# A change to a kernel

A Trainium2 kernel in raw Bass. Each change is traced through the code before it is run; then its result is given, and at the end why.

## The inputs

From the reference program:

~~~python
kernel_name = 'mk_adj_preln_d2_adj_r2_c76716'
_drawn_inputs = setup_inputs
def setup_inputs(seed: int=0):
    np.random.seed(seed)
    _w = jnp.asarray
    def _rec_inputs():
        import jax
        import jax.numpy as jnp
        _gk = jax.random.key(seed)
        x = -0.000929 + 1 * jax.random.normal(jax.random.fold_in(_gk, 1), (4096, 128), jnp.float32)
        _a = jax.random.bernoulli(jax.random.fold_in(_gk, 2), 0.00195312, (4096, 4096))
        _a = jnp.logical_or(_a, jnp.swapaxes(_a, -1, -2))
        _a = jnp.logical_or(_a, jnp.eye(4096, dtype=bool))
        adj = _a.astype(jnp.int32)
        return (x, adj)
    x, adj = _rec_inputs()
    def _L0_gnn_setup():
        import jax, jax.numpy as jnp
        import numpy as np
        from jax import lax
        N = 4096
        D = 128
        CHUNK = 128
        key = jax.random.key(seed)
        k1, k2 = jax.random.split(key)
        x = jax.random.normal(k1, (N, D), dtype=jnp.float32)
        adj = jax.random.randint(k2, (N, N), 0, 2, dtype=jnp.int32)
        return {'x': x, 'adj': adj}
    _L0_gnn_all = _L0_gnn_setup()
    _L0_gnn_in = {k: v for k, v in _L0_gnn_all.items() if k in ()}
    del _L0_gnn_all
    def _L1_gnn_setup():
        import jax, jax.numpy as jnp
        import numpy as np
        N = 4096
        D_IN = 128
        D_OUT = 128
        ALPHA = 0.2
        NEG = -9000000000000000.0
        key = jax.random.key(seed)
        k1, k2, k3, k4 = jax.random.split(key, 4)
        input = jax.random.normal(k1, (N, D_IN), dtype=jnp.float32)
        adj = jax.random.randint(k2, (N, N), 0, 2, dtype=jnp.int32)
        lim_w = 1.414 * np.sqrt(6.0 / (D_IN + D_OUT))
        W = jax.random.uniform(k3, (D_IN, D_OUT), jnp.float32, -lim_w, lim_w)
        lim_a = 1.414 * np.sqrt(6.0 / (2 * D_OUT + 1))
        a = jax.random.uniform(k4, (2 * D_OUT, 1), jnp.float32, -lim_a, lim_a)
        return {'input': input, 'adj': adj, 'W': W, 'a': a}
    _L1_gnn_all = _L1_gnn_setup()
    _L1_gnn_in = {k: v for k, v in _L1_gnn_all.items() if k in ('W', 'a')}
    del _L1_gnn_all
    return {'x': x, 'adj': adj, 'L1_gnn_W': _L1_gnn_in['W'], 'L1_gnn_a': _L1_gnn_in['a']}
def setup_inputs(seed=0):
    import zlib
    import numpy as np
    out = dict(_drawn_inputs(seed))
    spreads = {}
    factors = {}
    for name, (base, spread) in spreads.items():
        noise = np.random.default_rng([zlib.crc32(name.encode()), seed]).standard_normal(out[name].shape)
        drawn = base * np.exp(spread * noise) if base else spread * noise
        out[name] = jnp.asarray(drawn.astype(out[name].dtype))
    for name, factor in factors.items():
        out[name] = (out[name] * factor).astype(out[name].dtype)
    return out
~~~

## The kernel

This version passes the check below. Parts that the changes do not touch are left out, as marked.

~~~python
import math
import concourse.bass as bass
from concourse import mybir
from contextlib import ExitStack
F32, F16, I32, U16 = mybir.dt.float32, mybir.dt.float16, mybir.dt.int32, mybir.dt.uint16
ALU, ACT, AX = mybir.AluOpType, mybir.ActivationFunctionType, mybir.AxisListType
P = 128
N = 4096
D = 128
C = N // P
TI = 512
TILES = N // TI
ROWS = TI // P
PAIR = 2
STEPS = C // PAIR
UNIT = 4
UNITS = STEPS // UNIT
UCOLS = UNIT * PAIR * P
W = PAIR * TI
MARK = 1024.0
HSCALE = 4096.0
QUAD = 4
SUBSETS = 1 << QUAD
GROUPS = C // QUAD
WORDS = GROUPS * P
SLOTS = 8
NG = 3
MID = 64.5
EPS = 1e-5
FAR = 2.0 ** 93
ALPHA = 0.2
TINY = 1e-18
STEEP_LOG = 32.0
STEEP = math.exp(STEEP_LOG)
def gnn_two_layers(nc, x, adj, w, a, out):
    ctx = ExitStack()
    with ctx:
        def sb(name, shape, dt, at=None):
            return (at or ctx).enter_context(nc.sbuf_tensor(name, shape, dt))
# ... lines 40 to 44 left out
        edge_units = nc.dram_tensor("edge_units", (TILES * UNITS * P, UNIT * W), F16).ap()
        subset_max = nc.dram_tensor("subset_max", (SUBSETS * WORDS, D), F32).ap()
        w_in, x1_in = ctx.enter_context(nc.semaphore("w_in")), ctx.enter_context(nc.semaphore("x1_in"))
# ... lines 48 to 50 left out
        with ExitStack() as maxima:
            best = sb("best", [P, N], F32, maxima)
            left = sb("left", [P, C, D], F32, maxima)
            entry = sb("entry", [P, C, SLOTS], I32, maxima)
            found = sb("found", [P, NG, SLOTS, D], F32, maxima)
            with ExitStack() as layer0:
                h_hi = sb("h_hi", [P, C, D], F16, layer0)
# ... lines 58 to 60 left out
                layers(nc, adj, x_rows, w, a, edge_units, subset_max, out_rows, w_sb, a12, w_in, x1, x1_in, h_hi, h_lo, ident_h, ident32, order_w, bit_w, word,
                       best, left, entry, found)
def wait_apart(eng, sem, value, passed):
    eng.wait_ge(sem, value)
    eng.sem_inc(passed, 1)
def layers(nc, adj, x_rows, w, a, edge_units, subset_max, out_rows, w_sb, a12, w_in, hs, x1_in, h_hi, h_lo, ident_h, ident32, order_w, bit_w, word,
           best, left, entry, found):
    ctx = ExitStack()
    with ctx:
        sb = lambda name, shape, dt: ctx.enter_context(nc.sbuf_tensor(name, shape, dt))
        ps = lambda name, shape, dt: ctx.enter_context(nc.psum_tensor(name, shape, dt))
        sem = lambda name: ctx.enter_context(nc.semaphore(name))
        PAIRS = TILES * STEPS
        LAG = 7
        RESTS = 6
        KEEP = 2
        KEPT = 3
        STAGES = 4
        LOADS = PAIRS // KEEP
        AHEAD = 4
        KCOLS = KEEP * PAIR * P
        stage = sb("stage", [P, STAGES, ROWS, KCOLS], I32)
        ones_h = sb("ones_h", [P, P], F16)
        edge_t = sb("edge_t", [P, KEPT * KEEP, W], F16)
        depth = sb("depth", [P, 4, W], F16)
        first = sb("first", [P, 4, W], F16)
        second = sb("second", [P, 4, W], F16)
        rest = sb("rest", [P, RESTS, W], F16)
        acc = sb("acc", [P, 2, W], F32)
        keys = sb("keys", [P, 2, ROWS, WORDS], F32)
        tops = sb("tops", [P, C, SLOTS], F32)
        neg = sb("neg", [P, 1], F32)
        mid = sb("mid", [P, 1], F32)
        ones = sb("ones", [P, P], F32)
        over = sb("over", [P, 2], F32)
        over_flag = sb("over_flag", [1, 1], I32)
        den_flag = sb("den_flag", [1, 1], I32)
        pick_ps = [ps(f"pick_ps{i}", [P, W], F32) for i in range(2)]
        order_ps = ps("order_ps", [P, W], F32)
        flip_ps = ps("flip_ps", [P, W], F16)
        key_ps = ps("key_ps", [P, ROWS * P], F32)
        HALF = C // 2
        EIGHTH = C // 8
        QUARTER = C // 4
        xs = best.rearrange("p (c d) -> p c d", d=D)
        lent = found.rearrange("p n s d -> p (n s d)")
        word_i = lent[:, 0:WORDS].bitcast(I32).rearrange("p (g w) -> p g w", g=GROUPS)
        diff_i, diff = lent[:, WORDS:WORDS + P].bitcast(I32), lent[:, WORDS + P:WORDS + 2 * P]
        x_stats = lent[:, WORDS + 2 * P:WORDS + 2 * P + 6 * C].rearrange("p (c s) -> p c s", s=6)
        x_mom = lent[:, WORDS + 4 * P:WORDS + 4 * P + 2 * C].rearrange("p (c s) -> p c s", s=2)
        x_std, x_rstd, x_eps = lent[:, WORDS + 5 * P:WORDS + 5 * P + C], lent[:, WORDS + 6 * P:WORDS + 6 * P + C], lent[:, WORDS + 7 * P:WORDS + 7 * P + 1]
        x_in = [sem(f"x_in{i}") for i in range(4)]
        iotas, x_var, x_root, x_step = sem("iotas"), sem("x_var"), sem("x_root"), sem("x_step")
        hs_ready, hi_ready, lo_ready = sem("hs_ready"), sem("hi_ready"), sem("lo_ready")
        lo_first = sem("lo_first")
        landed = [sem(f"landed{i}") for i in range(STAGES)]
        kept = [sem(f"kept{i}") for i in range(KEPT)]
        consts_made = sem("consts_made")
        flipped, edge_ready, ordered = sem("flipped"), sem("edge_ready"), sem("ordered")
        first_ready, depth_ready, second_ready, rest_ready = sem("first_ready"), sem("depth_ready"), sem("second_ready"), sem("rest_ready")
        picked, raised = sem("picked"), sem("raised")
        digested, keyed, folded = sem("digested"), sem("keyed"), sem("folded")
        topped, entry_ready, halved, reduced = sem("topped"), sem("entry_ready"), sem("halved"), sem("reduced")
        gathered = [sem(f"gathered{i}") for i in range(NG)]
        chained, cleared = sem("subset_joined"), sem("subset_cleared")
        saved = [sem(f"saved{i}") for i in range(4)]
        saved_one = sem("saved_one")
        over_ready, over_summed, flag_ready = sem("over_ready"), sem("over_summed"), sem("flag_ready")
        again_go, again_in, again_sel, again_pick, again_max = (sem("again_" + e) for e in ("go", "in", "sel", "pick", "max"))
        apart_pe, apart_dve, apart_sp = (sem("apart_" + e) for e in ("pe", "dve", "sp"))
        CHAINS = ((3, 1, 2), (7, 3, 4), (15, 7, 8), (11, 3, 8), (5, 1, 4), (13, 5, 8), (6, 2, 4), (14, 6, 8), (9, 1, 8), (10, 2, 8), (12, 4, 8))
        SINGLES = {1: 0, 2: 1, 4: 2, 8: 3}
        subset_rows = subset_max.rearrange("(m p g) d -> m p g d", p=P, g=GROUPS)
        one_of = lambda b: hs.rearrange("p (g b) d -> p b g d", b=QUAD)[:, b, :, :]
        spare = lambda i: keys[:, 1, i, :].rearrange("p (g d) -> p g d", d=D)
        slot_of = {m: i % 4 for i, (m, _, _) in enumerate(CHAINS)}
        many_of = lambda m: one_of(SINGLES[m]) if m in SINGLES else spare(slot_of[m])
        GR = C // ROWS
        LAST = GR - 1
        PARTS = ((0, 2), (2, 4), (4, LAST), (LAST, GR))
        HALVED = (PAIRS - 1 - STEPS - 2 - LAG) // QUAD + 1
        part_of = lambda c: 0 if c < 2 * ROWS else 1 if c < 4 * ROWS else 2 if c < LAST * ROWS else 3
        EDGES = 4
        WEIGHTS = 6
        ALL = TILES * C
        PER = UNIT * PAIR
        x1, h, h_t = hs, left, best
        units = stage.rearrange("p s r k -> p s (r k)").bitcast(F16)
        weight = rest.rearrange("p s w -> p (s w)").bitcast(F32).rearrange("p (s t) -> p s t", t=TI)
        limit = depth[:, 0:2, :].rearrange("p s w -> p (s w)").bitcast(F32).rearrange("p (s t) -> p s t", t=TI)
        wide = keys.rearrange("p h r w -> p (h r w)")
        wh = wide[:, 0:C * (D + 1)].rearrange("p (c d) -> p c d", d=D + 1)
        att = wide[:, C * (D + 1):C * (D + 1) + 2 * ROWS * D].rearrange("p (t r d) -> p t r d", t=2, d=D)
        low = wide[:, C * (D + 1) + 2 * ROWS * D:C * (D + 1) + 4 * ROWS * D].rearrange("p (t r d) -> p t r d", t=2, d=D)
        room = acc.rearrange("p t w -> p (t w)")
        marks = [0]
        def carve(cols):
            marks[0] += cols
            return room[:, marks[0] - cols:marks[0]]
        w_t, a_wide, wa = carve(D), carve(2 * D), carve(2 * D)
        stats, mom = carve(6 * C).rearrange("p (c s) -> p c s", s=6), carve(2 * C).rearrange("p (c s) -> p c s", s=2)
        var, rstd, shift, square, std, eps = carve(C), carve(C), carve(C), carve(C), carve(C), carve(1)
        slope, gain, den, rden, source = carve(C), carve(C), carve(C), carve(C), carve(C)
        peaks, shifts, least, top = carve(4), carve(2), carve(3), carve(2)
        banks = [pick_ps[0][:, 0:TI], pick_ps[0][:, TI:W], pick_ps[1][:, 0:TI], pick_ps[1][:, TI:W],
                 order_ps[:, 0:TI], order_ps[:, TI:W], flip_ps[:, :].bitcast(F32), key_ps[:, :]]
        out_ps = lambda q, b: banks[q % 2 * ROWS + b]
        small_ps = banks[7]
        wt_ps, wa_ps, t_ps, turn_ps, spread_ps = (small_ps[:, 0:D], small_ps[:, D:3 * D], small_ps[:, 3 * D:3 * D + C], small_ps[0:1, 0:P],
                                                  small_ps[:, 3 * D + C:3 * D + C + 1])
        RING = ["col0", "col1", "wh0", "wh1", "col2", "col3", "wh2", "wh3", "col4", "col5", "col6", "wh4", "wh5", "wh6", "row7", "col7", "wh7", "source1"]
        ring = lambda name: banks[4 + RING.index(name) % 3]
        rows_put, joined, x1_made, wide_made = sem("rows_put"), sem("joined"), sem("x1_made"), sem("wide_made")
        small_put, small_took = sem("small_put"), sem("small_took")
        mom_made, std_made, scaled, step = sem("mom_made"), sem("std_made"), sem("ln2_scaled"), sem("ln2_step")
        h_made, col_put, col_took = sem("h_made"), sem("col_put"), sem("col_took")
        t_put, t_top, t_turned, t_all, t_spread, shifted = (sem("target_" + e) for e in ("put", "top", "turned", "all", "spread", "shifted"))
        curves = sem("curves_made")
        source_put, limited, capped = sem("source_put"), sem("limited"), sem("capped")
        wh_put, wh_made, wh_last = sem("wh_put"), sem("wh_made"), sem("wh_last")
        edge_in = [sem(f"edge_in{i}") for i in range(EDGES)]
        made, mixed, den_made, rden_made, normed = sem("made"), sem("mixed"), sem("den_made"), sem("rden_made"), sem("normed")
        low_made, low_exp, kept_made, summed_up, finished = sem("low_made"), sem("low_exp"), sem("kept_made"), sem("summed_up"), sem("finished")
        stored = [sem(f"stored{i}") for i in range(2)]
# ... lines 185 to 194 left out
        with nc.Block() as block:
            @block.sync
            def _(sp):
                def load(n):
                    q, u = n // (STEPS // KEEP), n % (STEPS // KEEP)
                    sp.dma_start(stage[:, n % STAGES, :, :],
                                 adj[q * TI:(q + 1) * TI, u * KCOLS:(u + 1) * KCOLS].rearrange("(r p) j -> p r j", p=P)).then_inc(landed[n % STAGES], 16)
                def keep(n):
                    at, m = n % KEPT * KEEP, n * KEEP // UNIT
                    to = n * KEEP % UNIT * W
                    sp.wait_ge(edge_ready, (n + 1) * KEEP)
                    sp.dma_start(edge_units[m * P:(m + 1) * P, to:to + KEEP * W],
                                 edge_t[:, at:at + KEEP, :].rearrange("p s n -> p (s n)")).then_inc(kept[n % KEPT], 16)
# ... lines 208 to 224 left out
                    sp.wait_ge(kept[i], 16 * len(range(i, LOADS, KEPT)))
                for m in range(EDGES):
                    sp.wait_ge(flipped, (LOADS - STAGES + m + 1) * KEEP)
                    sp.dma_start(units[:, m, :], edge_units[m * P:(m + 1) * P, :]).then_inc(edge_in[m], 16)
                sp.wait_ge(flag_ready, 1)
                redo = sp.value_load(over_flag[0:1, 0:1], min_val=0, max_val=1)
                with sp.If(redo > 0):
                    with sp.Fori(0, TILES) as q:
                        with sp.Fori(0, UNITS) as u:
                            with sp.Fori(0, UNIT * PAIR) as k:
                                wait_apart(sp, again_go, (q * UNITS + u) * (UNIT * PAIR) + k + 1, apart_sp)
                                sp.dma_start(edge_t[:, 0, 0:TI], edge_units[bass.ds((q * UNITS + u) * P, P), bass.ds(k * TI, TI)]).then_inc(again_in, 16)
                sp.end_ifs()
                for m in range(EDGES, TILES * UNITS):
                    sp.wait_ge(made, (m - EDGES + 1) * PER)
                    sp.dma_start(units[:, m % EDGES, :], edge_units[m * P:(m + 1) * P, :]).then_inc(edge_in[m % EDGES], 16)
                q = TILES - 1
                sp.wait_ge(last_done, 1)
                sp.dma_start(out_rows[:, q * ROWS:(q + 1) * ROWS, :], low[:, q % 2, :, :]).then_inc(last_stored, 16)
                sp.wait_ge(last_stored, 16)
                sp.wait_ge(stored[0], 16 * (TILES // 2))
                sp.wait_ge(stored[1], 16 * (TILES // 2 - 1))
                sp.wait_ge(flag_made, 1)
                redo = sp.value_load(den_flag[0:1, 0:1], min_val=0, max_val=1)
                with sp.If(redo > 0):
                    with sp.Fori(0, C) as r:
                        wait_apart(sp, redo_go, r + 1, passed_sp)
                        sp.dma_start(rows_i, adj[bass.ds(r * P, P), :]).then_inc(redo_in, 16)
                        wait_apart(sp, redo_done, r + 1, passed_sp)
                        sp.dma_start(out_rows[:, bass.ds(r, 1), :], low[:, 0, 0:1, :]).then_inc(redo_out, 16)
                    sp.wait_ge(redo_out, 16 * C)
                sp.end_ifs()
            @block.gpsimd
            def _(pool):
                pool.iota(diff_i, pattern=[[1, P]], base=0, channel_multiplier=-1).then_inc(iotas, 1)
                pool.iota(word_i, pattern=[[1, GROUPS], [GROUPS, P]], base=0, channel_multiplier=0).then_inc(iotas, 1)
                pool.wait_ge(hs_ready, 4)
                for i in range(2, 8):
                    pool.wait_ge(hi_ready, i // 2 + 1)
                    part = slice(i * EIGHTH, (i + 1) * EIGHTH)
                    nc.gpsimd.tensor_tensor(h_lo[:, part, :], hs[:, part, :], h_hi[:, part, :], ALU.subtract).then_inc(lo_ready, 1)
                pool.wait_ge(hs_ready, 4)
                for m, b in SINGLES.items():
                    nc.gpsimd.dma_start(subset_rows[m], one_of(b)).then_inc(saved_one, 16)
                for i, (m, part, bit) in enumerate(CHAINS):
                    pool.wait_ge(chained, i + 1)
                    nc.gpsimd.dma_start(subset_rows[m], spare(i % 4)).then_inc(saved[i % 4], 16)
                pool.wait_ge(saved[3], 32)
                nc.gpsimd.memset(spare(3), 0.0).then_inc(cleared, 1)
                pool.wait_ge(cleared, 1)
                nc.gpsimd.dma_start(subset_rows[0], spare(3)).then_inc(saved[3], 16)
                pool.wait_ge(saved_one, 64)
                for i in range(4):
                    pool.wait_ge(saved[i], 48)
                for n in range(C):
                    pool.wait_ge(entry_ready, n + 1)
                    if n >= NG:
                        pool.wait_ge(reduced, n - NG + 1)
                    for s in range(SLOTS):
                        pool.wait_ge(raised, min(2 * (STEPS + 2 + QUAD * n) + 4 + s, 2 * PAIRS))
                        nc.gpsimd.indirect_dma_start(found[:, n % NG, s, :], None, subset_max,
                                                     bass.IndirectOffsetOnAxis(entry[:, n, s:s + 1], 0)).then_inc(gathered[n % NG], 16)
                def cut(q):
                    if q >= 2:
                        pool.wait_ge(stored[q % 2], 16 * (q // 2))
                    pool.wait_ge(normed, (q + 1) * ROWS)
                    al, ll = att[:, q % 2, :, :], low[:, q % 2, :, :]
                    nc.gpsimd.tensor_scalar(ll, al, 0.0, None, ALU.min).then_inc(low_made, 1)
                    nc.gpsimd.tensor_scalar(al, al, 0.0, -1.0, ALU.max, ALU.add).then_inc(kept_made, 1)
                    pool.wait_ge(kept_made, q + 1)
                    nc.gpsimd.tensor_tensor(al, al, x1[:, q * ROWS:(q + 1) * ROWS, :], ALU.add).then_inc(summed_up, 1)
                    pool.wait_ge(summed_up, q + 1)
                    pool.wait_ge(low_exp, q + 1)
                    nc.gpsimd.tensor_tensor(ll, ll, al, ALU.add).then_inc(finished, 1)
                    pool.wait_ge(finished, q + 1)
                    nc.gpsimd.dma_start(out_rows[:, q * ROWS:(q + 1) * ROWS, :], ll).then_inc(stored[q % 2], 16)
                for q in range(TILES - 1):
                    cut(q)
            @block.scalar
            def _(act):
                def edges(g):
                    act.wait_ge(flipped, g + 1)
                    n = g // KEEP
                    if g % KEEP == 0 and n >= KEPT:
                        act.wait_ge(kept[n % KEPT], 16 * (n // KEPT))
                    nc.scalar.activation(edge_t[:, g % (KEPT * KEEP), :], flip_ps[:, :].bitcast(U16), ACT.Sign).then_inc(edge_ready, 1)
                def select(g):
                    act.wait_ge(ordered, g + 1)
                    if g >= 4:
                        act.wait_ge(picked, 2 * g - 7)
                        act.wait_ge(second_ready, g // 2 - 1)
                        act.wait_ge(rest_ready, g // 2 - 1)
                    nc.scalar.activation(first[:, g % 4, :], order_ps[:, :], ACT.Relu, scale=-1.0, bias=neg[:, :]).then_inc(first_ready, 1)
                    nc.scalar.activation(depth[:, g % 4, :], order_ps[:, :], ACT.Abs, bias=mid[:, :]).then_inc(depth_ready, 1)
                def key(n):
                    q, g = n // GROUPS, n % GROUPS
                    if n == GROUPS:
                        for i in range(4):
                            act.wait_ge(saved[i], 48)
                    if g == 0 and q >= 2:
                        act.wait_ge(topped, ROWS * (q - 1))
                    act.wait_ge(digested, 2 * n + 2)
                    nc.scalar.activation(keys[:, q % 2, :, g * P:(g + 1) * P], key_ps[:, :].rearrange("p (r w) -> p r w", w=P), ACT.Copy).then_inc(keyed, 1)
                def spread(i):
                    half = slice(i * HALF, (i + 1) * HALF)
                    act.wait_ge(x_var, i + 1)
                    nc.scalar.activation(x_std[:, half], x_mom[:, half, 1], ACT.Sqrt, bias=x_eps).then_inc(x_root, 1)
                def high(i):
                    part = slice(i * QUARTER, (i + 1) * QUARTER)
                    act.wait_ge(hs_ready, i + 1)
                    nc.scalar.activation(h_hi[:, part, :], hs[:, part, :], ACT.Copy).then_inc(hi_ready, 1)
                act.wait_ge(consts_made, 1)
                spread(0)
                edges(0)
                spread(1)
                high(0)
                edges(1)
                select(0)
                high(1)
                edges(2)
                select(1)
                edges(3)
# ... lines 347 to 358 left out
                def move(g):
                    act.wait_ge(col_put, g + 1)
                    nc.scalar.activation(group(h_t, g), ring(f"col{g}")[:, :], ACT.Copy).then_inc(col_took, 1)
                def root(i):
                    lo, hi = PARTS[i]
                    act.wait_ge(mom_made, i + 1)
                    nc.scalar.activation(std[:, lo * ROWS:hi * ROWS], mom[:, lo * ROWS:hi * ROWS, 1], ACT.Sqrt, bias=eps[:, :]).then_inc(std_made, 1)
                def normalise(i):
                    lo, hi = PARTS[i]
                    act.wait_ge(scaled, i + 1)
                    for g in range(lo, hi):
                        for c in range(g * ROWS, (g + 1) * ROWS):
                            nc.scalar.activation(h[:, c, :], x1[:, c, :], ACT.Relu, scale=rstd[:, c:c + 1], bias=shift[:, c:c + 1]).then_inc(h_made, 1)
                        if g > lo:
                            move(g - 1)
                    move(hi - 1)
                def curve(lo, hi):
                    act.wait_ge(t_put, hi)
                    nc.scalar.activation(slope[:, lo * ROWS:hi * ROWS], t_ps[:, lo * ROWS:hi * ROWS], ACT.Exp, scale=1.0 - ALPHA, bias=shifts[:, 0:1])
                    nc.scalar.activation(gain[:, lo * ROWS:hi * ROWS], t_ps[:, lo * ROWS:hi * ROWS], ACT.Exp, scale=ALPHA, bias=shifts[:, 1:2]).then_inc(curves, 1)
                def bound(q):
                    if q >= 2:
                        act.wait_ge(made, (q - 1) * C)
                    act.wait_ge(source_put, q + 1)
                    of = banks[3] if q == 0 else ring("source1") if q == 1 else out_ps(q, ROWS - 1)
                    nc.scalar.activation(limit[:, q % 2, :], of[:, :], ACT.Exp, scale=ALPHA - 1.0, bias=shifts[:, 0:1]).then_inc(limited, 1)
                def gather_wh(g):
                    act.wait_ge(wh_put, g + 1)
                    for c in range(g * ROWS, (g + 1) * ROWS):
                        nc.scalar.activation(wh[:, c, 0:D], ring(f"wh{g}")[:, c % ROWS * D:(c % ROWS + 1) * D], ACT.Copy, scale=gain[:, c:c + 1]).then_inc(wh_made, 1)
                def norm(q):
                    act.wait_ge(rden_made, q + 1)
                    if q >= 2:
                        act.wait_ge(finished, q - 1)
                    for b in range(ROWS):
                        r = q * ROWS + b
                        nc.scalar.activation(att[:, q % 2, b, :], out_ps(q, b)[:, 0:D], ACT.Copy, scale=rden[:, r:r + 1]).then_inc(normed, 1)
                    if q == TILES - 1:
                        act.wait_ge(last_low, 1)
                    else:
                        act.wait_ge(low_made, q + 1)
                    nc.scalar.activation(low[:, q % 2, :, :], low[:, q % 2, :, :], ACT.Exp).then_inc(low_exp, 1)
# ... lines 401 to 419 left out
                normalise(2)
                curve(4, LAST)
                act.wait_ge(curves, 3)
                for g in range(4, LAST):
                    gather_wh(g)
                root(3)
                normalise(3)
                curve(LAST, GR)
                act.wait_ge(curves, 4)
                gather_wh(LAST)
                bound(1)
                for q in range(TILES):
# ... lines 432 to 448 left out
            def _(pe):
# ... lines 450 to 463 left out
                def rank(g):
                    pe.wait_ge(edge_ready, g + 1)
                    if g >= 1:
                        pe.wait_ge(depth_ready, g)
                    for c in range(PAIR):
                        last = nc.tensor.matmul(order_ps[:, c * TI:(c + 1) * TI], order_w[:, :], edge_t[:, g % (KEPT * KEEP), c * TI:(c + 1) * TI],
                                                start=True, stop=True)
                    last.then_inc(ordered, 1)
                def pick(g, k):
                    p = g % STEPS
                    if k == 0:
# ... lines 475 to 477 left out
                        elif g < STEPS:
                            pe.wait_ge(lo_ready, g * PAIR // EIGHTH - 1)
                    else:
                        pe.wait_ge(second_ready, g // 2 + 1)
                    if g >= 1:
                        pe.wait_ge(raised, 2 * (g - 1) + k + 1)
                    s = first[:, g % 4, :] if k == 0 else second[:, g % 4, :]
                    for c in range(PAIR):
                        for part, half_h in enumerate((h_hi, h_lo)):
# ... lines 487 to 489 left out
                def digest(n, half):
                    if half == 0:
                        pe.wait_ge(rest_ready, n + 1)
                        if n >= 1:
                            pe.wait_ge(keyed, n)
                        nc.tensor.matmul(key_ps[:, :], ones_h[0:1, :], word[0:1, n % GROUPS:n % GROUPS + 1, :].broadcast_to((1, ROWS, P)), start=True, stop=False)
                    for r in range(half * ROWS // 2, (half + 1) * ROWS // 2):
                        for b in range(QUAD):
                            g, c = 2 * n + b // PAIR, b % PAIR
                            last = nc.tensor.matmul(key_ps[:, r * P:(r + 1) * P], rest[:, g % RESTS, c * TI + r * P:c * TI + (r + 1) * P],
                                                    bit_w[:, b, :], start=False, stop=r == ROWS - 1 and b == QUAD - 1)
                    last.then_inc(digested, 1)
# ... lines 502 to 524 left out
                with pe.If(redo > 0):
                    with pe.Fori(0, TILES) as q:
                        with pe.Fori(0, C) as c:
                            with pe.Fori(0, P // 2) as e:
                                wait_apart(pe, again_sel, (q * C + c) * (P // 2) + e + 1, apart_pe)
                                for k in range(2):
                                    for part, half_h in enumerate((h_hi, h_lo)):
                                        last = nc.tensor.matmul(pick_ps[0][:, k * TI:(k + 1) * TI], half_h[:, bass.ds(c, 1), :].rearrange("p c d -> p (c d)"),
                                                                first[:, 0, k * TI:(k + 1) * TI], start=part == 0, stop=part == 1)
                                last.then_inc(again_pick, 1)
                    pe.wait_ge(again_max, TILES * (C * (P // 2) + 3))
                pe.end_ifs()
                def rows(g):
                    if g == LAST:
                        pe.wait_ge(wh_made, 5 * ROWS)
                    elif g >= 4:
                        pe.wait_ge(joined, g - 3)
                    else:
                        pe.wait_ge(raised, 2 * PAIRS)
                    to = ring("row7") if g == LAST else banks[g % 4]
                    for c in range(ROWS):
                        last = nc.tensor.transpose(to[:, c * P:(c + 1) * P], best[:, (g * ROWS + c) * P:(g * ROWS + c + 1) * P], ident32[:, :])
                    last.then_inc(rows_put, 1)
                def columns(g):
# ... lines 549 to 554 left out
                    elif g == 4:
                        pe.wait_ge(col_took, 4)
                    elif g < LAST:
                        pe.wait_ge(wh_made, (g - 2) * ROWS)
                    else:
                        pe.wait_ge(wh_made, 6 * ROWS)
                    pe.wait_ge(h_made, (g + 1) * ROWS)
# ... lines 562 to 564 left out
                def targets(g):
                    pe.wait_ge(col_took, g + 1)
                    if g == 2:
                        pe.wait_ge(shifted, 2)
                        pe.wait_ge(curves, 1)
                    elif g == 4:
                        pe.wait_ge(curves, 2)
                    elif g == LAST:
                        pe.wait_ge(curves, 3)
                    for c in range(g * ROWS, (g + 1) * ROWS):
                        last = nc.tensor.matmul(t_ps[:, c:c + 1], h_t[:, c * P:(c + 1) * P], wa[:, 0:1], start=True, stop=True)
                    last.then_inc(t_put, 1)
                def sources(q):
                    if q == 0:
                        pe.wait_ge(joined, 4)
                        to = banks[3]
                    elif q == 1:
                        pe.wait_ge(joined, GR)
                        to = ring("source1")
                    else:
                        pe.wait_ge(normed, (q - 1) * ROWS)
                        to = out_ps(q, ROWS - 1)
                    nc.tensor.matmul(to[:, :], wa[:, D:2 * D], group(h_t, q), start=True, stop=True).then_inc(source_put, 1)
                def project(g):
# ... lines 589 to 596 left out
                    elif g == 3:
                        pe.wait_ge(col_took, 4)
                    elif g < LAST:
                        pe.wait_ge(col_took, g + 1)
                    else:
                        pe.wait_ge(wh_made, LAST * ROWS)
                    for c in range(g * ROWS, (g + 1) * ROWS):
                        last = nc.tensor.matmul(ring(f"wh{g}")[:, c % ROWS * D:(c % ROWS + 1) * D], h_t[:, c * P:(c + 1) * P], w_sb[:, :], start=True, stop=True)
                    last.then_inc(wh_put, 1)
                def mix(n):
# ... lines 607 to 612 left out
                    if c == 0:
                        if q == 0:
                            pe.wait_ge(joined, LAST)
                        elif q == 1:
                            pe.wait_ge(wh_made, C)
                            pe.wait_ge(curves, 4)
                            pe.wait_ge(t_all, 2)
                        else:
                            pe.wait_ge(normed, (q - 1) * ROWS)
                        pe.wait_ge(limited, q + 1)
# ... lines 623 to 648 left out
                for n in range(ALL):
                    mix(n)
                    q, c = n // C, n % C
                    if q == 0:
# ... lines 653 to 659 left out
                        if c == 11:
                            for g in range(4, LAST):
                                columns(g)
                                targets(g)
# ... lines 664 to 667 left out
                        if c == 15:
                            rows(LAST)
                        if c == LAST * ROWS - 2:
                            columns(LAST)
                            targets(LAST)
                        if c == LAST * ROWS - 1:
                            project(LAST)
                            sources(1)
                    elif c == 8 and q + 1 < TILES:
# ... lines 677 to 692 left out
                        for c in range(g * ROWS, (g + 1) * ROWS):
                            last = nc.tensor.matmul(banks[g][:, (c % ROWS) * D:(c % ROWS + 1) * D], h_t[:, c * P:(c + 1) * P], w_sb[:, :], start=True, stop=True)
                        last.then_inc(redo_put, 1)
                    pe.wait_ge(redo_wh, GR)
                    pe.wait_ge(redo_took, 10)
                    with pe.Fori(0, C) as r:
                        wait_apart(pe, redo_exp, r + 1, passed_pe)
                        for g in range(GR):
                            for c in range(ROWS):
                                last = nc.tensor.transpose(banks[0][:, c * P:(c + 1) * P], score[:, (g * ROWS + c) * P:(g * ROWS + c + 1) * P], ident32[:, :])
                            last.then_inc(redo_turn, 1)
                            wait_apart(pe, redo_move, r * GR + g + 1, passed_pe)
                            for c in range(ROWS):
                                last = nc.tensor.matmul(banks[1][:, 0:D + 1], weight[:, 0, c * P:(c + 1) * P], wh[:, g * ROWS + c, :],
                                                        start=g == 0 and c == 0, stop=g == GR - 1 and c == ROWS - 1)
                            last.then_inc(redo_mix, 1)
                pe.end_ifs()
            @block.vector
            def _(dve):
                V = nc.vector
                def chain(i):
                    m, part, bit = CHAINS[i]
                    if i >= 4:
                        dve.wait_ge(saved[i % 4], 16 * (i // 4))
                    if i:
                        dve.wait_ge(chained, i)
                    V.tensor_tensor(spare(i % 4), many_of(part), one_of(SINGLES[bit]), ALU.max).then_inc(chained, 1)
                def seconds(m):
                    at = 2 * m % 4
                    dve.wait_ge(depth_ready, 2 * m + 2)
                    if m >= 2:
                        dve.wait_ge(picked, 4 * (m - 1))
                    V.tensor_scalar(second[:, at:at + 2, :], depth[:, at:at + 2, :], MID - 1, None, ALU.is_equal).then_inc(second_ready, 1)
                def rests(m):
                    at, to = 2 * m % 4, 2 * m % RESTS
                    if 2 * m >= RESTS:
                        dve.wait_ge(digested, 2 * (m - RESTS // 2 + 1))
                    V.tensor_scalar(rest[:, to:to + 2, :], depth[:, at:at + 2, :], MID - 1.5, None, ALU.is_lt).then_inc(rest_ready, 1)
                def take(g, k):
                    q, p = g // STEPS, g % STEPS
                    dve.wait_ge(picked, 2 * g + k + 1)
                    if p == 0 and k == 0:
                        if q >= 2:
                            dve.wait_ge(folded, q - 1)
                        V.tensor_scalar(acc[:, q % 2, :], pick_ps[k][:, :], 0.0, None, ALU.max).then_inc(raised, 1)
                    else:
                        dve.wait_ge(raised, 2 * g + k)
                        V.tensor_tensor(acc[:, q % 2, :], pick_ps[k][:, :], acc[:, q % 2, :], ALU.max).then_inc(raised, 1)
                def fold(q):
                    dve.wait_ge(raised, 2 * (q + 1) * STEPS)
                    V.tensor_tensor(best[:, q * TI:(q + 1) * TI], acc[:, q % 2, 0:TI], acc[:, q % 2, TI:W], ALU.max).then_inc(folded, 1)
                def search(n):
                    dve.wait_ge(keyed, (n // ROWS + 1) * GROUPS)
                    V.max(tops[:, n, :], keys[:, n // ROWS % 2, n % ROWS, :]).then_inc(topped, 1)
                def name(n):
                    dve.wait_ge(topped, n + 1)
                    V.tensor_copy(entry[:, n, :], tops[:, n, :]).then_inc(entry_ready, 1)
                def halve(n, i):
                    have = SLOTS >> i + 1
                    if i == 0:
                        dve.wait_ge(gathered[n % NG], 16 * SLOTS * (n // NG + 1))
                    else:
                        dve.wait_ge(halved, 2 * n + i)
                    low, high = found[:, n % NG, 0:have, :], found[:, n % NG, have:2 * have, :]
                    if have > 1:
                        V.tensor_tensor(low, low, high, ALU.max).then_inc(halved, 1)
                    else:
                        V.tensor_tensor(left[:, n:n + 1, :], low, high, ALU.max).then_inc(reduced, 1)
                steps = [0]
                def follow(ins):
                    steps[0] += 1
                    ins.then_inc(x_step, 1)
                    dve.wait_ge(x_step, steps[0])
                def x_stat(i):
                    for k in range(2 * i, 2 * i + 2):
                        dve.wait_ge(x_in[k], 16)
                        for c in range(k * QUARTER, (k + 1) * QUARTER):
                            last = V.bn_stats(x_stats[:, c, :], xs[:, c, :])
                    follow(last)
                def x_moments(i):
                    for c in range(i * HALF, (i + 1) * HALF):
                        last = V.bn_aggr(x_mom[:, c, :], x_stats[:, c, :])
                    last.then_inc(x_var, 1)
                def x_scale(i):
                    half = slice(i * HALF, (i + 1) * HALF)
                    dve.wait_ge(x_var, i + 1)
                    dve.wait_ge(x_root, i + 1)
                    follow(V.reciprocal(x_rstd[:, half], x_std[:, half]))
                    follow(V.tensor_tensor(x_std[:, half], x_rstd[:, half], x_rstd[:, half], ALU.mult))
                    follow(V.scalar_tensor_tensor(out=x_std[:, half], in0=x_mom[:, half, 1], scalar=x_eps, in1=x_std[:, half], op0=ALU.add, op1=ALU.mult))
                    follow(V.tensor_scalar(x_std[:, half], x_std[:, half], -0.5, 1.5, ALU.mult, ALU.add))
                    follow(V.scalar_tensor_tensor(out=x_rstd[:, half], in0=x_rstd[:, half], scalar=HSCALE, in1=x_std[:, half], op0=ALU.mult, op1=ALU.mult))
                    for k in range(2 * i, 2 * i + 2):
                        if k == 3:
                            dve.wait_ge(hi_ready, 1)
                            V.tensor_tensor(h_lo[:, 0:QUARTER, :], hs[:, 0:QUARTER, :], h_hi[:, 0:QUARTER, :], ALU.subtract).then_inc(lo_first, 1)
                        for c in range(k * QUARTER, (k + 1) * QUARTER):
                            last = V.tensor_scalar(hs[:, c, :], xs[:, c, :], x_mom[:, c, 0:1], x_rstd[:, c:c + 1], ALU.subtract, ALU.mult)
                        last.then_inc(hs_ready, 1)
                V.memset(x_eps, EPS)
                V.memset(neg[:, :], 1.0 - MARK)
                V.memset(mid[:, :], MARK - MID)
                V.memset(ones[:, :], 1.0)
                V.memset(ones_h[:, :], 1.0)
                dve.wait_ge(iotas, 1)
                follow(V.tensor_copy(diff, diff_i))
                V.tensor_scalar(ident_h[:, :], diff, 0.0, None, ALU.is_equal)
                follow(V.tensor_scalar(ident32[:, :], diff, 0.0, -MARK, ALU.is_equal, ALU.mult))
                follow(V.scalar_tensor_tensor(out=order_w[:, :], in0=diff, scalar=0.0, in1=ident32[:, :], op0=ALU.is_gt, op1=ALU.add))
                V.tensor_scalar(ident32[:, :], diff, 0.0, None, ALU.is_equal)
                for b in range(QUAD):
                    V.tensor_scalar(bit_w[:, b, :], diff, 0.0, float(WORDS << b), ALU.is_equal, ALU.mult)
                dve.wait_ge(iotas, 2)
                V.tensor_copy(word[:, :, :], word_i).then_inc(consts_made, 1)
                x_stat(0)
                x_moments(0)
                x_stat(1)
                x_moments(1)
                for i in range(2):
                    x_scale(i)
                dve.wait_ge(hs_ready, 4)
# ... lines 814 to 835 left out
                for n in range((PAIRS - 1 - STEPS - 2) // QUAD + 1, C):
                    search(n)
                    name(n)
                    if HALVED + n - LAST * ROWS < LAST * ROWS - 1:
                        for i in range(3):
                            halve(HALVED + n - LAST * ROWS, i)
                dve.wait_ge(entry_ready, C)
                V.tensor_reduce(over[:, 0:1], tops[:, :, SLOTS - 1], AX.X, ALU.max).then_inc(topped, 1)
                dve.wait_ge(topped, C + 1)
                V.tensor_scalar(over[:, 1:2], over[:, 0:1], float(WORDS), None, ALU.is_ge).then_inc(over_ready, 1)
# ... lines 846 to 849 left out
                with dve.If(redo > 0):
                    dve.wait_ge(folded, TILES)
                    with dve.Fori(0, TILES) as q:
                        V.memset(acc[:, 0, :], 0.0).then_inc(again_max, 1)
                        with dve.Fori(0, C) as c:
                            V.sem_inc(again_go, 1)
                            wait_apart(dve, again_in, (q * C + c + 1) * 16, apart_dve)
                            with dve.Fori(0, P // 2) as e:
                                for k in range(2):
                                    last = V.tensor_scalar(first[:, 0, k * TI:(k + 1) * TI], edge_t[:, 0, 0:TI], ident32[:, bass.ds(e * 2 + k, 1)], None,
                                                           ALU.mult)
                                last.then_inc(again_sel, 1)
# ... lines 862 to 866 left out
                        wait_apart(dve, again_max, q * (C * (P // 2) + 3) + C * (P // 2) + 2, apart_dve)
                        V.tensor_tensor(best[:, bass.ds(q * TI, TI)], best[:, bass.ds(q * TI, TI)], acc[:, 0, 0:TI], ALU.max).then_inc(again_max, 1)
                        wait_apart(dve, again_max, (q + 1) * (C * (P // 2) + 3), apart_dve)
                dve.end_ifs()
                count = [0]
                def link(ins):
                    count[0] += 1
                    ins.then_inc(step, 1)
                    dve.wait_ge(step, count[0])
                def merge(g):
                    dve.wait_ge(rows_put, g + 1)
                    of = ring("row7") if g == LAST else banks[g % 4]
                    lg = left[:, g * ROWS:(g + 1) * ROWS, :].rearrange("p c d -> p (c d)")
                    V.tensor_tensor(lg, of[:, :], lg, ALU.max).then_inc(joined, 1)
                def add(g):
                    dve.wait_ge(joined, g + 1)
                    xg = x1[:, g * ROWS:(g + 1) * ROWS, :].rearrange("p c d -> p (c d)")
                    lg = left[:, g * ROWS:(g + 1) * ROWS, :].rearrange("p c d -> p (c d)")
                    V.scalar_tensor_tensor(out=xg, in0=lg, scalar=1.0 / HSCALE, in1=xg, op0=ALU.mult, op1=ALU.add).then_inc(x1_made, 1)
# ... lines 886 to 899 left out
                def scales(i):
                    lo, hi = PARTS[i]
                    cut = lambda t: t[:, lo * ROWS:hi * ROWS]
                    mean, spread = mom[:, lo * ROWS:hi * ROWS, 0], mom[:, lo * ROWS:hi * ROWS, 1]
                    V.tensor_scalar(cut(var), spread, EPS, None, ALU.add)
                    dve.wait_ge(std_made, i + 1)
                    link(V.reciprocal(cut(rstd), cut(std)))
                    link(V.tensor_tensor(cut(square), cut(rstd), cut(rstd), ALU.mult))
                    link(V.tensor_tensor(cut(square), cut(square), cut(var), ALU.mult))
                    link(V.tensor_scalar(cut(square), cut(square), -0.5, 1.5, ALU.mult, ALU.add))
                    link(V.tensor_tensor(cut(rstd), cut(rstd), cut(square), ALU.mult))
                    V.scalar_tensor_tensor(out=cut(shift), in0=mean, scalar=-1.0, in1=cut(rstd), op0=ALU.mult, op1=ALU.mult).then_inc(scaled, 1)
                def cap(q):
                    dve.wait_ge(limited, q + 1)
                    V.tensor_scalar(limit[:, q % 2, :], limit[:, q % 2, :], STEEP, None, ALU.min).then_inc(capped, 1)
                    dve.wait_ge(capped, q + 1)
                def weigh(n):
                    q, c = n // C, n % C
                    m, k = q * UNITS + c // PER, c % PER
                    if k == 0:
                        dve.wait_ge(edge_in[m % EDGES], 16 * (m // EDGES + 1))
                    if n >= WEIGHTS:
                        dve.wait_ge(mixed, n - WEIGHTS + 1)
                    V.scalar_tensor_tensor(out=weight[:, n % WEIGHTS, :], in0=limit[:, q % 2, :], scalar=slope[:, c:c + 1],
                                           in1=units[:, m % EDGES, k * TI:(k + 1) * TI], op0=ALU.max, op1=ALU.mult).then_inc(made, 1)
                def invert(q):
                    dve.wait_ge(mixed, (q + 1) * C)
                    for b in range(ROWS):
                        r = q * ROWS + b
                        V.tensor_copy(den[:, r:r + 1], out_ps(q, b)[:, D:D + 1]).then_inc(den_made, 1)
                    dve.wait_ge(den_made, (q + 1) * ROWS)
                    V.reciprocal(rden[:, q * ROWS:(q + 1) * ROWS], den[:, q * ROWS:(q + 1) * ROWS]).then_inc(rden_made, 1)
# ... lines 932 to 939 left out
                for i in range(3):
                    halve(LAST * ROWS - 1, i)
                moments(*PARTS[1])
                dve.wait_ge(t_put, 2)
# ... lines 944 to 955 left out
                for n in range(ALL):
                    q, c = n // C, n % C
                    if q == 0:
                        if c == 6:
                            dve.wait_ge(reduced, LAST * ROWS)
                            moments(*PARTS[2])
                            for i in range(3):
# ... lines 963 to 974 left out
                        if c == 16:
                            dve.wait_ge(curves, 3)
                            V.tensor_copy(wh[:, 4 * ROWS:LAST * ROWS, D], gain[:, 4 * ROWS:LAST * ROWS]).then_inc(wh_last, 1)
                        if c == 18:
                            for i in range(3):
# ... lines 980 to 982 left out
                        if c == 20:
                            scales(3)
                        if c == LAST * ROWS:
                            dve.wait_ge(curves, 4)
                            V.tensor_copy(wh[:, LAST * ROWS:C, D], gain[:, LAST * ROWS:C]).then_inc(wh_last, 1)
                            dve.wait_ge(t_put, GR)
                            V.tensor_reduce(peaks[:, 2:3], t_ps, AX.X, ALU.max).then_inc(t_all, 1)
# ... lines 990 to 1021 left out
                with dve.If(redo > 0):
# ... lines 1023 to 1029 left out
                    STEPS_R = 8
                    with dve.Fori(0, C) as r:
                        V.sem_inc(redo_go, 1)
                        V.tensor_scalar(score, target[:, :], source[:, bass.ds(r, 1)], None, ALU.add).then_inc(redo_step, 1)
                        wait_apart(dve, redo_step, r * STEPS_R + 1, passed_dve)
                        V.scalar_tensor_tensor(out=score, in0=score, scalar=ALPHA, in1=score, op0=ALU.mult, op1=ALU.max).then_inc(redo_step, 1)
# ... lines 1036 to 1052 left out
                        wait_apart(dve, redo_step, r * STEPS_R + 7, passed_dve)
                        V.tensor_tensor(att[:, 0, 0:1, :], att[:, 0, 1:2, :], x1[:, bass.ds(r, 1), :], ALU.add).then_inc(redo_step, 1)
                        wait_apart(dve, redo_step, r * STEPS_R + 8, passed_dve)
                        wait_apart(dve, redo_lexp, r + 1, passed_dve)
# ... lines 1057 to 1059 left out
def kernel(x, adj, L1_gnn_W, L1_gnn_a):
# ... lines 1061 to 1065 left out
    for name, arr in (("x", x), ("adj", adj), ("w", L1_gnn_W), ("a", L1_gnn_a)):
        arr = np.ascontiguousarray(arr)
        arrays[name] = arr
        args.append(nc.dram_tensor(name, arr.shape, mybir.dt.from_np(arr.dtype), kind="ExternalInput").ap())
    out = nc.dram_tensor("out", (N, D), F32, kind="ExternalOutput").ap()
# ... lines 1071 to 1074 left out
~~~

## The check

Each version is built for the chip and then run in the instruction-level simulator with its race detector on. The run must end, and the outputs must be finite and agree with the reference within bounds. A version can fail by a data race, a semaphore race, a deadlock, NaN or inf, wrong values, a read of memory that it has not written, or a refusal by the build. The simulator fills memory that was never written with NaN and refuses most reads of bytes that still belong to an earlier tile.

## Change 1, to the kernel above

~~~diff
--- before.py
+++ after.py
@@ -121,7 +121,7 @@
         picked, raised = sem("picked"), sem("raised")
         digested, keyed, folded = sem("digested"), sem("keyed"), sem("folded")
         topped, entry_ready, halved, reduced = sem("topped"), sem("entry_ready"), sem("halved"), sem("reduced")
-        gathered = [sem(f"gathered{i}") for i in range(NG)]
+        gathered = [[sem(f"gathered{i}_{k}") for k in range(2)] for i in range(NG)]
         chained, cleared = sem("subset_joined"), sem("subset_cleared")
         saved = [sem(f"saved{i}") for i in range(4)]
         saved_one = sem("saved_one")
@@ -282,8 +282,11 @@
                         pool.wait_ge(reduced, n - NG + 1)
                     for s in range(SLOTS):
                         pool.wait_ge(raised, min(2 * (STEPS + 2 + QUAD * n) + 4 + s, 2 * PAIRS))
+                        if n >= LAST * ROWS - 1:
+                            b, t = (n, s - 2) if s >= 2 else (n - 1, SLOTS + s - 2)
+                            pool.wait_ge(gathered[b % NG][t % 2], 16 * (SLOTS // 2 * (b // NG) + t // 2 + 1))
                         nc.gpsimd.indirect_dma_start(found[:, n % NG, s, :], None, subset_max,
-                                                     bass.IndirectOffsetOnAxis(entry[:, n, s:s + 1], 0)).then_inc(gathered[n % NG], 16)
+                                                     bass.IndirectOffsetOnAxis(entry[:, n, s:s + 1], 0)).then_inc(gathered[n % NG][s % 2], 16)
                 def cut(q):
                     if q >= 2:
                         pool.wait_ge(stored[q % 2], 16 * (q // 2))
@@ -750,7 +753,8 @@
                 def halve(n, i):
                     have = SLOTS >> i + 1
                     if i == 0:
-                        dve.wait_ge(gathered[n % NG], 16 * SLOTS * (n // NG + 1))
+                        for k in range(2):
+                            dve.wait_ge(gathered[n % NG][k], 16 * SLOTS // 2 * (n // NG + 1))
                     else:
                         dve.wait_ge(halved, 2 * n + i)
                     low, high = found[:, n % NG, 0:have, :], found[:, n % NG, have:2 * have, :]
~~~

### Trace

1. The diff, hunk by hunk.
 - Declaration: `gathered` goes from NG=3 semaphores to a 3 by 2 nest, indexed by slot `n % NG` and parity.
 - Pool: for `n >= LAST * ROWS - 1`, that is n = 27..31, one extra wait on `gathered[b % NG][t % 2]` before each indirect DMA. Each DMA now increments `gathered[n % NG][s % 2]`.
 - Vector `halve(n, 0)`: one wait becomes two, one per parity. No buffer, bank, shape or address changes.

2. Names and resources. The new names run `gathered0_0` to `gathered2_1`, all distinct. Three semaphores are added. The printed declarations come to about 101 before the change, and the hidden ones sit in ten or so lines, so the 256 of the Trainium skill's overview are far off. `b` and `t` are locals of the Pool function; `b` was a loop variable of the finished SINGLES loop, and `cut` reads neither. The printed users of `gathered` are the two edited places. The left-out lines cannot be inspected for others.

3. Does the Vector total match? Per n, s = 0,2,4,6 go to parity 0 and s = 1,3,5,7 to parity 1: 4 × 16 = 64 each. The wait is `16 * SLOTS // 2 * (n // NG + 1)`, evaluated left to right as 64 × (n // 3 + 1).
 - n = 0: 64.
 - n = 14 (slot 2, fifth use): 64 × 5 = 320.
 - n = 31 (slot 1, users 1,4,..,31, eleven of them): 64 × 11 = 704.
 Each equals everything issued to that semaphore through that n. Both parities are waited before `V.tensor_tensor(low, low, high, ALU.max)`, so all eight rows of `found` have landed.

4. Can a later gather's increments fill an earlier count? The Trainium skill's DMA page warns that two DMAs in flight on one semaphore can satisfy an intermediate count before the earlier one has landed. The next user of a slot is n + 3, and it first passes `pool.wait_ge(reduced, n - NG + 1)`. For n = 17 that is reduced >= 15, incremented at the end of `halve(14, 2)`, itself behind both parity waits. Within one n the Vector wait takes the full total, so the order in which the four same-parity DMAs finish is immaterial.

5. Are the new Pool waits intermediate counts that several DMAs can meet? Take n = 27, slot 0, n // 3 = 9. Entry requires reduced >= 25, so gathers 24 landed and both `gathered[0]` semaphores hold 64 × 9 = 576.
 - s = 0: b = 26, t = 6, `gathered[2][0]` >= 16 × (4×8 + 3 + 1) = 576. Slot 2 was used by 2,5,..,26, nine times: 576, the full issued total. The unthrottled four of n = 26 can finish in any order.
 - s = 1: t = 7, `gathered[2][1]` >= 576, likewise.
 - s = 2: t = 0, `gathered[0][0]` >= 16 × 37 = 592. Only s = 0 is outstanding there, since s = 2 is issued after the wait.
 - s = 3: t = 1, `gathered[0][1]` >= 592, only s = 1 outstanding.
 - s = 7: t = 5, 16 × (36 + 2 + 1) = 624; parity 1 has had s = 1,3,5 issued, 576 + 48 = 624.
 Every partial count equals all increments issued so far, with one DMA in flight per semaphore. No other increment can meet it.

6. Later trips. n = 28, s = 0: b = 27, t = 6, `gathered[0][0]` >= 16 × (36 + 4) = 640 = 64 × 10. n = 30, slot 0: reduced >= 28 is passed first, base 640; s = 2 waits 16 × 41 = 656. n = 31, s = 7: slot 1, 16 × (40 + 3) = 688 = 640 + 48. All consistent.

7. Can the added waits block for ever? Each names DMAs Pool has already issued, and their `entry` offsets were ready through `entry_ready`. A DMA engine itself waits on no semaphore, so they complete. The threshold never includes the DMA about to be issued. HALVED is 102 // 4 + 1 = 26, and the Vector loop from n = 28 runs `halve(26)`, which needs only gathers through 26; names 29, 30 and 31 follow without waiting on later gathers. `halve(27, i)` follows after the loop and releases n = 30. No cycle is added.

8. Does the delay expose data? Readers of `found` go through step 3, overwriters through `reduced`; `cut` starts after the gathers in Pool order and has its own waits. Offsets and values are unchanged, and waits are legal on Pool.

9. Weighing: no fault found. The riskiest new access is the partial wait at n = 27, s = 2 (592), closed by `pool.wait_ge(reduced, n - NG + 1)` together with the one-in-flight spacing per parity. The remaining doubt is a hidden user of `gathered`. The forecast is a pass.

Verdict before the run: it passes the check (chance of passing: 95 in 100).

### Result

The version passed the check. It also gave the right result on a Trainium2 chip.

## Why change 1 passed

A near version failed with a semaphore race:

~~~text
SemaphoreRace: Pool (I-1457) waits for semaphore $140 gathered2 >= 1136, which can be met by Pool (I-1423) (incremented it to 1040), Pool (I-1427) (incremented it to 1056), Pool (I-1431) (incremented it to 1072), Pool (I-1435) (incremented it to 1088), Pool (I-1439) (incremented it to 1104), Pool (I-1443) (incremented it to 1120), Pool (I-1447) (incremented it to 1136) and also by Pool (I-1427) (incremented it to 1056), Pool (I-1431) (incremented it to 1072), Pool (I-1435) (incremented it to 1088), Pool (I-1439) (incremented it to 1104), Pool (I-1443) (incremented it to 1120), Pool (I-1447) (incremented it to 1136), Pool (I-1451) (incremented it to 1152): on hardware the wait may pass after  [cut]
~~~

From that version to this one:

~~~diff
--- before.py
+++ after.py
@@ -122,5 +122,5 @@
         digested, keyed, folded = sem("digested"), sem("keyed"), sem("folded")
         topped, entry_ready, halved, reduced = sem("topped"), sem("entry_ready"), sem("halved"), sem("reduced")
-        gathered = [sem(f"gathered{i}") for i in range(NG)]
+        gathered = [[sem(f"gathered{i}_{k}") for k in range(2)] for i in range(NG)]
         chained, cleared = sem("subset_joined"), sem("subset_cleared")
         saved = [sem(f"saved{i}") for i in range(4)]
@@ -285,7 +285,7 @@
                         if n >= LAST * ROWS - 1:
                             b, t = (n, s - 2) if s >= 2 else (n - 1, SLOTS + s - 2)
-                            pool.wait_ge(gathered[b % NG], 16 * (SLOTS * (b // NG) + t + 1))
+                            pool.wait_ge(gathered[b % NG][t % 2], 16 * (SLOTS // 2 * (b // NG) + t // 2 + 1))
                         nc.gpsimd.indirect_dma_start(found[:, n % NG, s, :], None, subset_max,
-                                                     bass.IndirectOffsetOnAxis(entry[:, n, s:s + 1], 0)).then_inc(gathered[n % NG], 16)
+                                                     bass.IndirectOffsetOnAxis(entry[:, n, s:s + 1], 0)).then_inc(gathered[n % NG][s % 2], 16)
                 def cut(q):
                     if q >= 2:
@@ -754,5 +754,6 @@
                     have = SLOTS >> i + 1
                     if i == 0:
-                        dve.wait_ge(gathered[n % NG], 16 * SLOTS * (n // NG + 1))
+                        for k in range(2):
+                            dve.wait_ge(gathered[n % NG][k], 16 * SLOTS // 2 * (n // NG + 1))
                     else:
                         dve.wait_ge(halved, 2 * n + i)
~~~

The risky place is the new Pool wait inside a batch of gathers. The Trainium skill's DMA page states the rule: two DMAs in flight on one semaphore can meet an intermediate count before the earlier one has landed.

The near version waited `gathered[b % NG]` for `16 * (SLOTS * (b // NG) + t + 1)`. The message's 1136 is 16 × 71, which is b = 26, t = 6, asked at n = 27, s = 0. All eight gathers of n = 26 were already issued, up to 1152. The message lists two sets of increments that reach 1136: one with I-1423 and without I-1451, the other the reverse. The count could not say which seven had landed.

`then_inc(gathered[n % NG][s % 2], 16)` with the wait on `gathered[b % NG][t % 2]` removes this. The same trip now asks 16 × (32 + 3 + 1) = 576 on parity 0, which is everything issued there. From s = 2 on, the DMA issued just before has the other parity, so each wait again names the full issued total of its semaphore. With a single semaphore those trips were likely ambiguous too (not run).

`halve` waits for both parities at 64 × (n // NG + 1), and `pool.wait_ge(reduced, n - NG + 1)` holds back the next user of the slot.

The trace in hindsight. The forecast was right, by the right cause. Step 5 decided it: its 576, 592 and 624 recount correctly, each the full amount issued on that semaphore. Step 6's 640, 656 and 688 also hold, as do step 3's 64, 320 and 704.

Step 5 is false in "with one DMA in flight per semaphore": at n = 27, s = 0, four gathers of n = 26 can be in flight on `gathered[2][0]`. The wait is safe there because 576 is the full total, as the same step says earlier.

Step 2 left open a hidden user of `gathered` and the hidden semaphore declarations; the accepted build and the passing run settle both.

To carry over. When a throttle waits on a DMA semaphore partway through a batch, check at each trip that the threshold equals everything issued so far on that semaphore, or that each issued increment it leaves out is ordered after those it counts; alternating two semaphores makes this hold when one newer DMA stays in flight.
